# A change to a kernel

A Trainium2 kernel in Tile for eight cores. Each change is traced through the code before it is run; then its result is given, and at the end why.

## The inputs

From the reference program:

~~~python
kernel_name = 'mk_xattn_seq_d2_seqx_r2_0ebb34'
~~~

The reference program's inputs, by name, type and shape, before any split over the cores:

~~~text
x: bfloat16 [4, 2048, 512]
ctx_1024: bfloat16 [4, 77, 512]
L0_xattn_Wq: bfloat16 [512, 512]
L0_xattn_Wk: bfloat16 [512, 512]
L0_xattn_Wv: bfloat16 [512, 512]
L0_xattn_gamma_x: bfloat16 [512]
L0_xattn_beta_x: bfloat16 [512]
L0_xattn_gamma_f: bfloat16 [512]
L0_xattn_beta_f: bfloat16 [512]
L1_xattn_W_qkv: bfloat16 [1536, 512]
L1_xattn_b_qkv: bfloat16 [1536]
L1_xattn_W_o: bfloat16 [512, 512]
L1_xattn_b_o: bfloat16 [512]
L1_xattn_ln_gamma: bfloat16 [512]
L1_xattn_ln_beta: bfloat16 [512]
~~~

## The kernel

This version passes the check below.

~~~python
import numpy as np
import ml_dtypes
import concourse.bass as bass
import concourse.tile as tile
from concourse import mybir
from concourse.libnrt import (
    PhysicalAddress,
    get_dma_mask_from_physical,
    logical_to_physical_core_id,
)
BF = mybir.dt.bfloat16
F32 = mybir.dt.float32
AF = mybir.ActivationFunctionType
ALU = mybir.AluOpType
POOL = mybir.EngineType.Pool
SP = mybir.EngineType.SP
D = 512
NK = 77
SCALE = 1.0 / float(np.sqrt(32.0))
EPS = 1e-5
def input_shard_spec():
    return {}
def kernel(tc, ins, outs):
    nc = tc.nc
    out = outs[0][:, :, :].flatten_outer_dims()
    x = ins["x"][:, :, :].flatten_outer_dims()
    ctx = ins["ctx_1024"][:, :, :].flatten_outer_dims()
    out_v = out[:, :].rearrange("(r p c) d -> c p r d", r=8, p=128)
    ident_np = np.eye(128, dtype=np.float32).astype(ml_dtypes.bfloat16)
    ident_d = nc.inline_tensor(ident_np, name="ident_c")
    from contextlib import ExitStack
    with ExitStack() as es:
        const = es.enter_context(tc.tile_pool(name="const", bufs=1))
        wk = es.enter_context(tc.tile_pool(name="work", bufs=2))
        sm = es.enter_context(tc.tile_pool(name="small", bufs=4))
        ps_m = es.enter_context(tc.tile_pool(name="ps_m", bufs=2, space=bass.MemoryType.PSUM))
        ps_s = es.enter_context(tc.tile_pool(name="ps_s", bufs=4, space=bass.MemoryType.PSUM))
        ps_o = es.enter_context(tc.tile_pool(name="ps_o", bufs=2, space=bass.MemoryType.PSUM))
        pid = nc.sync.partition_id()
        def ctile(shape, name, dt=BF):
            return const.tile(shape, dt, name=name)
        ident = ctile([128, 128], "ident")
        ctx_sb = ctile([NK, D], "ctx_sb")
        prm = ctile([28, 128], "prm")
        x_sb = ctile([128, 8, D], "x_sb")
        w0 = {n: ctile([128, 4, D], n) for n in ("Wk", "Wq", "Wv")}
        wqkvT = ctile([128, 4, 3 * D], "wqkvT")
        woT = ctile([128, 4, D], "woT")
        bo = ctile([1, D], "bo")
        ones = ctile([1, 128], "ones")
        g_b = ctile([128, D], "g_b")
        b_b = ctile([128, D], "b_b")
        xr = x[bass.ds(pid * 1024, 1024), :].rearrange("(p c) d -> p c d", p=128)
        def wload(eng, n):
            eng.dma_start(out=w0[n][:], in_=ins["L0_xattn_" + n][:, :].rearrange("(j p) d -> p j d", p=128))
        def xload(c0, c1):
            nc.sync.dma_start(out=x_sb[:, c0:c1, :], in_=xr[:, c0:c1, :])
        nc.scalar.dma_start(out=ident[:], in_=ident_d[:, :])
        vecs = [("L0_xattn_gamma_f", 8), ("L0_xattn_beta_f", 12), ("L0_xattn_gamma_x", 0), ("L0_xattn_beta_x", 4)]
        for n, k in vecs:
            nc.scalar.dma_start(out=prm[k:k + 4, :], in_=ins[n][:].rearrange("(j p) -> j p", p=128))
        nc.scalar.dma_start(out=prm[16:28, :], in_=ins["L1_xattn_b_qkv"][:].rearrange("(j p) -> j p", p=128))
        nc.scalar.preload_act_table_set("natural_log_exp_and_others")
        nc.sync.dma_start(out=ctx_sb[:], in_=ctx[bass.ds((pid // 2) * NK, NK), :])
        xload(0, 2)
        wload(nc.sync, "Wk")
        wload(nc.sync, "Wq")
        xload(2, 4)
        wload(nc.sync, "Wv")
        nc.sync.dma_start_transpose(out=wqkvT[:], in_=ins["L1_xattn_W_qkv"][:, :])
        xload(4, 8)
        nc.sync.dma_start_transpose(out=woT[:], in_=ins["L1_xattn_W_o"][:, :])
        nc.sync.dma_start(out=bo[:], in_=ins["L1_xattn_b_o"][:].unsqueeze(0))
        for t, n in ((g_b, "L1_xattn_ln_gamma"), (b_b, "L1_xattn_ln_beta")):
            nc.sync.dma_start(out=t[:], in_=ins[n][:].partition_broadcast(128))
        eps_t = ctile([128, 1], "eps_t", F32)
        nc.vector.memset(eps_t[:], EPS)
        nc.vector.memset(ones[:], 1.0)
        recv = [ctile([128, 7, D], f"recv{c}") for c in range(8)]
        cK = [ctile([128, 4, 96], f"cK{l}") for l in range(2)]
        cA = [ctile([128, 4, 2, 64], f"cA{l}") for l in range(2)]
        cB = [ctile([128, 4, 4, 32], f"cB{l}") for l in range(2)]
        kT = [ctile([128, 4, 96], f"kT{l}") for l in range(2)]
        vp = [ctile([128, 4, 2, 2, 33], f"vp{l}") for l in range(2)]
        vr = [ctile([128, 4, 4, 33], f"vr{l}") for l in range(2)]
        for l in range(2):
            nc.gpsimd.memset(cK[l][:, :, NK:96], 0.0)
            nc.gpsimd.memset(kT[l][:, :, NK:96], 0.0)
            nc.gpsimd.memset(vp[l][:], 0.0)
            nc.gpsimd.memset(vr[l][:], 0.0)
            for gi in range(2):
                nc.gpsimd.memset(vp[l][64 * gi:64 * gi + 64, :, :, gi, 32], 1.0)
            for g in range(4):
                nc.gpsimd.memset(vr[l][32 * g:32 * g + 13, :, g, 32], 1.0)
        def rstd_of(mv, n, nm):
            p = mv.shape[0]
            l = sm.tile([p, n], F32, name="lnv_" + nm)
            r = sm.tile([p, n], F32, name="rstd_" + nm)
            nc.scalar.activation(out=l[:], in_=mv[:, 0:n, 1], func=AF.Ln, bias=eps_t[:p, :], scale=1.0)
            nc.scalar.activation(out=r[:], in_=l[:], func=AF.Exp, scale=-0.5)
            return r
        def ln_stats(src, mv, k):
            st = sm.tile([src.shape[0], 6], F32, name="st")
            nc.vector.bn_stats(out=st[:], in_=src)
            nc.vector.bn_aggr(out=mv[:, k, :], in_=st[:])
        def affine(eng, dst, src, g, b):
            if eng == "act":
                kw = {}
                if g is not None:
                    kw["scale"] = g
                if b is not None:
                    kw["bias"] = b
                nc.scalar.activation(out=dst, in_=src, func=AF.Identity if kw else AF.Copy, **kw)
            elif g is not None:
                nc.vector.tensor_scalar(out=dst, in0=src, scalar1=g, scalar2=b, op0=ALU.mult, op1=ALU.add)
            elif b is not None:
                nc.vector.tensor_scalar(out=dst, in0=src, scalar1=b, scalar2=None, op0=ALU.add)
            else:
                nc.vector.tensor_copy(out=dst, in_=src)
        pp = ps_m.tile([128, 28], BF, name="pp", tag="mm")
        nc.tensor.transpose(pp[:], prm[:], ident[0:28, 0:28])
        prmT = ctile([128, 28], "prmT", F32)
        nc.vector.tensor_copy(out=prmT[:], in_=pp[:])
        def col(k, j):
            return None if k is None else prmT[:, 4 * k + j:4 * k + j + 1]
        GX, BX, GF, BFc, BQ, BK, BV = range(7)
        def wsl(l, kind, j, c0, c1):
            if l == 0:
                return w0["W" + kind][:, j, c0:c1]
            o = {"q": 0, "k": D, "v": 2 * D}[kind]
            return wqkvT[:, j, o + c0:o + c1]
        def k_prep(l, eng):
            if l == 0:
                mvc = sm.tile([NK, 1, 2], F32, name="mvc")
                ln_stats(ctx_sb[:], mvc, 0)
                rc = rstd_of(mvc, 1, "c")
                src = ctile([NK, D], "fn")
                nc.vector.tensor_scalar(out=src[:], in0=ctx_sb[:], scalar1=mvc[:, 0, 0:1], scalar2=rc[:, 0:1],
                                        op0=ALU.subtract, op1=ALU.mult)
            else:
                src = ctx_sb
            pt = ps_m.tile([128, 4, NK + 1], BF, name="pt", tag="mm")
            for j in range(4):
                nc.tensor.transpose(pt[:, j, 0:NK], src[:, j * 128:(j + 1) * 128], ident[0:NK, 0:NK])
            if l == 0:
                for j in range(4):
                    affine(eng, cK[l][:, j, 0:NK], pt[:, j, 0:NK], col(GF, j), col(BFc, j))
            else:
                affine(eng, cK[l][:, :, 0:NK], pt[:, :, 0:NK], None, None)
            for gi in range(2):
                nc.gpsimd.tensor_copy(out=cA[l][:, :, gi, :], in_=cK[l][:, :, 0:64])
            for g in range(4):
                nc.gpsimd.tensor_copy(out=cB[l][:, :, g, :], in_=cK[l][:, :, 64:96])
            pk = ps_m.tile([128, 4, NK], F32, name="pk", tag="mm")
            for g in range(4):
                for j in range(4):
                    nc.tensor.matmul(pk[:, g, :], wsl(l, "k", j, g * 128, g * 128 + 128), cK[l][:, j, 0:NK],
                                     start=(j == 0), stop=(j == 3))
            if l == 0:
                affine(eng, kT[l][:, :, 0:NK], pk[:], None, None)
            else:
                for g in range(4):
                    affine(eng, kT[l][:, g, 0:NK], pk[:, g, :], None, col(BK, g))
        def v_prep(l, eng):
            pv = ps_m.tile([128, 512], F32, name="pv", tag="mm")
            for j in range(4):
                nc.tensor.matmul(pv[:], cA[l][:, j, :, :].rearrange("p a b -> p (a b)"), wsl(l, "v", j, 0, D),
                                 start=(j == 0), stop=(j == 3))
            for gi in range(2):
                rows = slice(64 * gi, 64 * gi + 64)
                affine(eng, vp[l][rows, :, :, gi, 0:32].rearrange("q r p e -> q p r e"),
                       pv[rows, :].rearrange("q (p gi r e) -> q p gi r e", p=2, gi=2, r=4)[:, :, gi, :, :], None, None)
            pw = ps_m.tile([128, 512], F32, name="pw", tag="mm")
            for j in range(4):
                nc.tensor.matmul(pw[:], cB[l][:, j, :, :].rearrange("p a b -> p (a b)"), wsl(l, "v", j, 0, D),
                                 start=(j == 0), stop=(j == 3))
            for g in range(4):
                rows = slice(32 * g, 32 * g + 32)
                affine(eng, vr[l][rows, :, g, 0:32], pw[rows, 128 * g:128 * g + 128].rearrange("q (r e) -> q r e", r=4),
                       None, None)
        NT, NC_ = 2, 4
        N = NT * 128
        PE, ACT_, DVE_ = mybir.EngineType.PE, mybir.EngineType.Activation, mybir.EngineType.DVE
        X, T, Q, PX, Y, X1, MV, FN, CT, PO = ({} for _ in range(10))
        rden = ctile([128, 2, 8, 4, 4], "rden", F32)
        def norm0(c, pool_norm):
            mv = sm.tile([128, NT, 2], F32, name="mv0")
            for t in range(NT):
                ln_stats(x_sb[:, NT * c + t, :], mv, t)
            r = rstd_of(mv, NT, "x")
            X[c] = []
            for t in range(NT):
                n = wk.tile([128, 512], BF, name=f"xn{t}", bufs=3)
                e = nc.gpsimd if pool_norm else nc.vector
                e.tensor_scalar(out=n[:], in0=x_sb[:, NT * c + t, :], scalar1=mv[:, t, 0:1],
                                scalar2=r[:, t:t + 1], op0=ALU.subtract, op1=ALU.mult)
                X[c].append(n)
        def transposed(k, srcs, g, b, engs):
            pt = ps_m.tile([128, 4, N], BF, name="ptr", tag="mm")
            for j in range(4):
                for t in range(NT):
                    nc.tensor.transpose(pt[:, j, t * 128:t * 128 + 128], srcs[t][:, j * 128:(j + 1) * 128], ident[:])
            dst = wk.tile([128, 4, N], BF, name=f"T_{k[0]}", bufs=3)
            if g is None and b is None:
                w = 4 // len(engs)
                for i, e in enumerate(engs):
                    affine(e, dst[:, i * w:i * w + w, :], pt[:, i * w:i * w + w, :], None, None)
            else:
                for j in range(4):
                    affine(engs[j], dst[:, j, :], pt[:, j, :], col(g, j), col(b, j))
            T[k] = dst
        def project(l, c, half, b, engs):
            if half == 0:
                Q[l, c] = wk.tile([128, 4, N], BF, name=f"qT{l}")
            qT, srcT = Q[l, c], T[l, c]
            g0 = 2 * half
            pq = ps_m.tile([128, 2, N], F32, name="pq", tag="mm")
            for g in range(2):
                for j in range(4):
                    o = (g0 + g) * 128
                    nc.tensor.matmul(pq[:, g, :], wsl(l, "q", j, o, o + 128), srcT[:, j, :],
                                     start=(j == 0), stop=(j == 3))
            if b is None:
                affine(engs[half], qT[:, g0:g0 + 2, :], pq[:], None, None)
            else:
                for g in range(2):
                    affine(engs[half], qT[:, g0 + g, :], pq[:, g, :], None, col(b, g0 + g))
        def scores(l, c, t):
            qT = Q[l, c]
            cs = slice(t * 128, t * 128 + 128)
            ss = [ps_s.tile([128, 3, 128], F32, name="s") for _ in range(4)]
            for p in range(2):
                for gi in range(2):
                    for r in range(4):
                        rows = slice(32 * r, 32 * r + 32)
                        nc.tensor.matmul(ss[r][64 * gi:64 * gi + 64, p, :], kT[l][rows, 2 * p + gi, 0:64],
                                         qT[rows, 2 * p + gi, cs], start=True, stop=True,
                                         tile_position=(32 * r, 64 * gi), skip_group_check=True)
            for g in range(4):
                for r in range(4):
                    rows = slice(32 * r, 32 * r + 32)
                    nc.tensor.matmul(ss[r][32 * g:32 * g + 32, 2, :], kT[l][rows, g, 64:96], qT[rows, g, cs],
                                     start=True, stop=True, tile_position=(32 * r, 32 * g), skip_group_check=True)
            P = []
            for r in range(4):
                pt = wk.tile([128, 3, 128], BF, name=f"P{r}", bufs=3)
                nc.scalar.activation(out=pt[:], in_=ss[r][:], func=AF.Exp, scale=SCALE)
                P.append(pt)
            PX[l, c, t] = P
        def values(l, c, t):
            P = PX[l, c, t]
            y = wk.tile([128, 512], BF, name=f"y{l}{t}", bufs=2)
            yv = y[:].rearrange("q (g r e) -> q r g e", g=4, r=4)
            for h in range(2):
                o = ps_o.tile([128, 2, 4, 33], F32, name="o")
                for i in range(2):
                    r = 2 * h + i
                    of = o[:, i, :, :].rearrange("q g e -> q (g e)")
                    nc.tensor.matmul(of, P[r][:, 2, :], vr[l][:, r, :, :].rearrange("q g e -> q (g e)"),
                                     start=True, stop=False, skip_group_check=True)
                    for p in range(2):
                        nc.tensor.matmul(of[:, 66 * p:66 * p + 66], P[r][:, p, :],
                                         vp[l][:, r, p, :, :].rearrange("q g e -> q (g e)"),
                                         start=False, stop=True, skip_group_check=True)
                rd = rden[:, l, NT * c + t, 2 * h:2 * h + 2, :]
                nc.vector.reciprocal(out=rd, in_=o[:, :, :, 32])
                nc.vector.tensor_tensor(out=yv[:, 2 * h:2 * h + 2, :, :], in0=o[:, :, :, 0:32],
                                        in1=rd.unsqueeze(3).broadcast_to([128, 2, 4, 32]), op=ALU.mult)
            Y[l, c, t] = y
        def add_x(c, t, e):
            z = wk.tile([128, 512], BF, name=f"x1_{t}", bufs=3)
            e.tensor_tensor(out=z[:], in0=Y[0, c, t][:], in1=x_sb[:, NT * c + t, :], op=ALU.add)
            X1[c, t] = z
        def outp(c, t):
            po = ps_m.tile([128, 512], F32, name="po", tag="mm")
            cs = slice(t * 128, (t + 1) * 128)
            nc.tensor.matmul(po[:], ones[:], bo[:], start=True, stop=False, skip_group_check=True)
            for j in range(4):
                nc.tensor.matmul(po[:], T[2, c][:, j, cs], woT[:, j, :], start=False, stop=False, skip_group_check=True)
            for j in range(4):
                nc.tensor.matmul(po[:, j * 128:j * 128 + 128], T[1, c][:, j, cs], ident[:], start=False, stop=(j == 3),
                                 skip_group_check=True)
            mv = sm.tile([128, 1, 2], F32, name="mv1")
            ln_stats(po[:], mv, 0)
            PO[c, t] = (po, mv)
        def outn(c, t):
            po, mv = PO[c, t]
            r = rstd_of(mv, 1, "f")
            n = wk.tile([128, 512], BF, name="xfn", bufs=3)
            nc.vector.tensor_scalar(out=n[:], in0=po[:], scalar1=mv[:, 0, 0:1], scalar2=r[:, 0:1],
                                    op0=ALU.subtract, op1=ALU.mult)
            FN[c, t] = n
        def outg(cc, c, t, e):
            n = FN[c, t]
            g = wk.tile([128, 512], BF, name="xfg")
            e.tensor_tensor(out=g[:], in0=n[:], in1=g_b[:], op=ALU.mult)
            f = ctile([128, 512], f"fin{NT * c + t}")
            e.tensor_tensor(out=f[:], in0=g[:], in1=b_b[:], op=ALU.add)
            deliver(cc, NT * c + t, f)
        def deliver(cc, c, f):
            nc.sync.dma_start(out=out_v[c, :, 0, :], in_=f[:])
            for arm in tc.SwitchCoreId([POOL, SP], n=256):
                rank = arm.logical % 8
                base = arm.logical - rank
                node = arm.node_id_4 & 1
                phys = [logical_to_physical_core_id(base + r, node, trn_type="TRN2") for r in range(8)]
                dst = PhysicalAddress.from_phys(phys[0])
                masks = [get_dma_mask_from_physical(phys[r], phys[0]) for r in range(8)]
                if rank == 0:
                    cc.wait_entry_barrier(synchronizes=[recv[c][:]])
                    cc.wait_inc(cc.sems[c], sum(bin(k).count("1") for k in masks[1:]), acquire=[recv[c][:]])
                    nc.sync.dma_start(out=out_v[c, :, 1:8, :], in_=recv[c][:])
                else:
                    cc.remote_dma(recv[c][:, rank - 1, :], f[:], remote_sem=cc.sems[c], pid=dst.pnc,
                                  routing_id=dst.rid, dma_engine_mask=masks[rank])
        A4, V4 = ["act"] * 4, ["dve"] * 4
        with tc.collective(replica_groups=[list(range(8))], shared_outs=[r[:] for r in recv], sems=8) as cc, \
                tc.manual_schedule(engines={PE}):
            def T0(c):
                transposed((0, c), X[c], GX, BX, V4)
            def P0(c, h):
                project(0, c, h, None, A4)
            def T1(c):
                transposed((1, c), [X1[c, t] for t in range(NT)], None, None, ["act"])
            def P1(c, h):
                project(1, c, h, BQ, A4)
            def V0(c, t):
                values(0, c, t)
                add_x(c, t, nc.vector)
            def V1(c, t):
                values(1, c, t)
            def T2(c):
                transposed((2, c), [Y[1, c, t] for t in range(NT)], None, BV, A4)
            def at(fn, c, *a):
                if 0 <= c < NC_:
                    fn(c, *a)
            norm0(0, False)
            T0(0)
            k_prep(0, "dve")
            P0(0, 0)
            P0(0, 1)
            for s in range(NC_ + 3):
                at(lambda c: scores(0, c, 0), s)
                if s == 0:
                    v_prep(0, "dve")
                if s == 1:
                    v_prep(1, "dve")
                at(lambda c: values(1, c, 1), s - 2)
                if s + 1 < NC_:
                    norm0(s + 1, False)
                    T0(s + 1)
                at(lambda c: scores(0, c, 1), s)
                at(T2, s - 2)
                at(lambda c: V0(c, 0), s)
                at(P0, s + 1 if s + 1 < NC_ else -1, 0)
                at(lambda c: scores(1, c, 0), s - 1)
                at(lambda c: V0(c, 1), s)
                at(lambda c: outp(c, 0), s - 2)
                at(P0, s + 1 if s + 1 < NC_ else -1, 1)
                at(T1, s)
                at(lambda c: outp(c, 1), s - 2)
                at(lambda c: scores(1, c, 1), s - 1)
                at(lambda c: outn(c, 0), s - 2)
                if s == 0:
                    k_prep(1, "dve")
                at(lambda c: V1(c, 0), s - 1)
                at(P1, s, 0)
                at(lambda c: outn(c, 1), s - 2)
                at(P1, s, 1)
                at(lambda c: outg(cc, c, 0, nc.vector if c == 3 else nc.gpsimd), s - 2)
                at(lambda c: outg(cc, c, 1, nc.vector if c == 3 else nc.gpsimd), s - 2)
~~~

## The check

Each version is built for the chip and then run in the instruction-level simulator with its race detector on. The run must end, and the outputs must be finite and agree with the reference within bounds. A version can fail by a data race, a semaphore race, a deadlock, NaN or inf, wrong values, a read of memory that it has not written, or a refusal by the build. The simulator fills memory that was never written with NaN and refuses most reads of bytes that still belong to an earlier tile. Tile gives a tile its slot at its first write; tiles of one tag take their slots in the order in which the code first writes them, while other ready work may be reordered; a deadlock over slots is found when the kernel is built. The race detector takes semaphore waits and drains, with what follows from them, as order. Queue order serves between TensorE's matmuls and transposes, except in the row-tile case below; on another engine it does not order a compute instruction's write after an earlier compute instruction's read, whatever the distance. It also counts as data races, when nothing orders them, two engines on one PSUM bank and 32-partition quadrant, reads included; two matmuls from different row tiles of one tiling mode into one bank and quadrant; and two Pool instructions in which different Q7 cores both read or both write the same 16 partitions, the cores being counted from each operand's start partition. A wait on an engine's compute instruction covers its earlier compute instructions. Most reads of SBUF or PSUM bytes last written under another tensor's name are refused, padding included.

## Change 1, to the kernel above

~~~diff
--- before.py
+++ after.py
@@ -41,13 +41,15 @@
             return const.tile(shape, dt, name=name)
         ident = ctile([128, 128], "ident")
         ctx_sb = ctile([NK, D], "ctx_sb")
-        prm = ctile([28, 128], "prm")
+        prm = ctile([16, 128], "prm")
+        prb = ctile([12, 128], "prb")
         x_sb = ctile([128, 8, D], "x_sb")
         w0 = {n: ctile([128, 4, D], n) for n in ("Wk", "Wq", "Wv")}
         wqkvT = ctile([128, 4, 3 * D], "wqkvT")
         woT = ctile([128, 4, D], "woT")
-        bo = ctile([1, D], "bo")
-        ones = ctile([1, 128], "ones")
+        bo_b = ctile([128, D], "bo_b")
+        bo2 = ctile([128, D], "bo2", F32)
+        warm = ctile([128, D], "warm")
         g_b = ctile([128, D], "g_b")
         b_b = ctile([128, D], "b_b")
         xr = x[bass.ds(pid * 1024, 1024), :].rearrange("(p c) d -> p c d", p=128)
@@ -59,7 +61,6 @@
         vecs = [("L0_xattn_gamma_f", 8), ("L0_xattn_beta_f", 12), ("L0_xattn_gamma_x", 0), ("L0_xattn_beta_x", 4)]
         for n, k in vecs:
             nc.scalar.dma_start(out=prm[k:k + 4, :], in_=ins[n][:].rearrange("(j p) -> j p", p=128))
-        nc.scalar.dma_start(out=prm[16:28, :], in_=ins["L1_xattn_b_qkv"][:].rearrange("(j p) -> j p", p=128))
         nc.scalar.preload_act_table_set("natural_log_exp_and_others")
         nc.sync.dma_start(out=ctx_sb[:], in_=ctx[bass.ds((pid // 2) * NK, NK), :])
         xload(0, 2)
@@ -70,12 +71,13 @@
         nc.sync.dma_start_transpose(out=wqkvT[:], in_=ins["L1_xattn_W_qkv"][:, :])
         xload(4, 8)
         nc.sync.dma_start_transpose(out=woT[:], in_=ins["L1_xattn_W_o"][:, :])
-        nc.sync.dma_start(out=bo[:], in_=ins["L1_xattn_b_o"][:].unsqueeze(0))
+        nc.sync.dma_start(out=prb[:], in_=ins["L1_xattn_b_qkv"][:].rearrange("(j p) -> j p", p=128))
+        nc.sync.dma_start(out=bo_b[:], in_=ins["L1_xattn_b_o"][:].partition_broadcast(128))
         for t, n in ((g_b, "L1_xattn_ln_gamma"), (b_b, "L1_xattn_ln_beta")):
             nc.sync.dma_start(out=t[:], in_=ins[n][:].partition_broadcast(128))
         eps_t = ctile([128, 1], "eps_t", F32)
         nc.vector.memset(eps_t[:], EPS)
-        nc.vector.memset(ones[:], 1.0)
+        nc.vector.memset(warm[:], 0.0)
         recv = [ctile([128, 7, D], f"recv{c}") for c in range(8)]
         cK = [ctile([128, 4, 96], f"cK{l}") for l in range(2)]
         cA = [ctile([128, 4, 2, 64], f"cA{l}") for l in range(2)]
@@ -117,10 +119,15 @@
                 nc.vector.tensor_scalar(out=dst, in0=src, scalar1=b, scalar2=None, op0=ALU.add)
             else:
                 nc.vector.tensor_copy(out=dst, in_=src)
-        pp = ps_m.tile([128, 28], BF, name="pp", tag="mm")
-        nc.tensor.transpose(pp[:], prm[:], ident[0:28, 0:28])
         prmT = ctile([128, 28], "prmT", F32)
-        nc.vector.tensor_copy(out=prmT[:], in_=pp[:])
+        def columns(src, n, k):
+            pp = ps_m.tile([128, 16], BF, name="pp", tag="mm")
+            nc.tensor.transpose(pp[:, 0:n], src[:], ident[0:n, 0:n])
+            nc.vector.tensor_copy(out=prmT[:, k:k + n], in_=pp[:, 0:n])
+        def warmup(n):
+            for _ in range(n):
+                w = ps_m.tile([128, 512], F32, name="warm_ps", tag="mm")
+                nc.tensor.matmul(w[:], warm[:, 0:128], warm[:], start=True, stop=True)
         def col(k, j):
             return None if k is None else prmT[:, 4 * k + j:4 * k + j + 1]
         GX, BX, GF, BFc, BQ, BK, BV = range(7)
@@ -129,28 +136,29 @@
                 return w0["W" + kind][:, j, c0:c1]
             o = {"q": 0, "k": D, "v": 2 * D}[kind]
             return wqkvT[:, j, o + c0:o + c1]
-        def k_prep(l, eng):
-            if l == 0:
-                mvc = sm.tile([NK, 1, 2], F32, name="mvc")
-                ln_stats(ctx_sb[:], mvc, 0)
-                rc = rstd_of(mvc, 1, "c")
-                src = ctile([NK, D], "fn")
-                nc.vector.tensor_scalar(out=src[:], in0=ctx_sb[:], scalar1=mvc[:, 0, 0:1], scalar2=rc[:, 0:1],
-                                        op0=ALU.subtract, op1=ALU.mult)
-            else:
-                src = ctx_sb
+        fn = ctile([NK, D], "fn")
+        def c_norm():
+            mvc = sm.tile([NK, 1, 2], F32, name="mvc")
+            ln_stats(ctx_sb[:], mvc, 0)
+            rc = rstd_of(mvc, 1, "c")
+            nc.vector.tensor_scalar(out=fn[:], in0=ctx_sb[:], scalar1=mvc[:, 0, 0:1], scalar2=rc[:, 0:1],
+                                    op0=ALU.subtract, op1=ALU.mult)
+        def c_prep(l):
+            src = ctx_sb if l else fn
             pt = ps_m.tile([128, 4, NK + 1], BF, name="pt", tag="mm")
             for j in range(4):
                 nc.tensor.transpose(pt[:, j, 0:NK], src[:, j * 128:(j + 1) * 128], ident[0:NK, 0:NK])
             if l == 0:
                 for j in range(4):
-                    affine(eng, cK[l][:, j, 0:NK], pt[:, j, 0:NK], col(GF, j), col(BFc, j))
+                    affine("dve" if j % 2 else "act", cK[l][:, j, 0:NK], pt[:, j, 0:NK], col(GF, j), col(BFc, j))
             else:
-                affine(eng, cK[l][:, :, 0:NK], pt[:, :, 0:NK], None, None)
+                affine("dve", cK[l][:, :, 0:NK], pt[:, :, 0:NK], None, None)
+        def c_copies(l):
             for gi in range(2):
                 nc.gpsimd.tensor_copy(out=cA[l][:, :, gi, :], in_=cK[l][:, :, 0:64])
             for g in range(4):
                 nc.gpsimd.tensor_copy(out=cB[l][:, :, g, :], in_=cK[l][:, :, 64:96])
+        def k_prep(l, eng):
             pk = ps_m.tile([128, 4, NK], F32, name="pk", tag="mm")
             for g in range(4):
                 for j in range(4):
@@ -181,7 +189,7 @@
         NT, NC_ = 2, 4
         N = NT * 128
         PE, ACT_, DVE_ = mybir.EngineType.PE, mybir.EngineType.Activation, mybir.EngineType.DVE
-        X, T, Q, PX, Y, X1, MV, FN, CT, PO = ({} for _ in range(10))
+        X, T, Q, PX, Y, X1, XB, FN, CT, PO = ({} for _ in range(10))
         rden = ctile([128, 2, 8, 4, 4], "rden", F32)
         def norm0(c, pool_norm):
             mv = sm.tile([128, NT, 2], F32, name="mv0")
@@ -268,26 +276,40 @@
                                         in1=rd.unsqueeze(3).broadcast_to([128, 2, 4, 32]), op=ALU.mult)
             Y[l, c, t] = y
         def add_x(c, t, e):
-            z = wk.tile([128, 512], BF, name=f"x1_{t}", bufs=3)
+            z = wk.tile([128, 512], BF, name=f"x1_{t}", bufs=4)
             e.tensor_tensor(out=z[:], in0=Y[0, c, t][:], in1=x_sb[:, NT * c + t, :], op=ALU.add)
             X1[c, t] = z
+        def add_b(c, t):
+            z = X1[c, t]
+            zb = wk.tile([128, 512], BF, name=f"x1b_{t}", bufs=3)
+            nc.gpsimd.tensor_tensor(out=zb[:], in0=z[:], in1=bo2[:], op=ALU.add)
+            XB[c, t] = zb
+        def bias_o():
+            bvb = ctile([128, 4, 128], "bvb")
+            for j in range(4):
+                nc.vector.tensor_copy(out=bvb[:, j, :], in_=col(BV, j).broadcast_to([128, 128]))
+            pb = ps_m.tile([128, 512], F32, name="pb", tag="mm")
+            for j in range(4):
+                nc.tensor.matmul(pb[:], bvb[:, j, :], woT[:, j, :], start=(j == 0), stop=(j == 3))
+            nc.vector.tensor_tensor(out=bo2[:], in0=pb[:], in1=bo_b[:], op=ALU.add)
+        def T2(c, t):
+            pt = ps_m.tile([128, 4, 128], BF, name="pt2", tag="mm")
+            for j in range(4):
+                nc.tensor.transpose(pt[:, j, :], Y[1, c, t][:, j * 128:(j + 1) * 128], ident[:])
+            dst = wk.tile([128, 4, 128], BF, name="T2", bufs=3)
+            affine("act", dst[:], pt[:], None, None)
+            CT[c, t] = dst
         def outp(c, t):
             po = ps_m.tile([128, 512], F32, name="po", tag="mm")
-            cs = slice(t * 128, (t + 1) * 128)
-            nc.tensor.matmul(po[:], ones[:], bo[:], start=True, stop=False, skip_group_check=True)
-            for j in range(4):
-                nc.tensor.matmul(po[:], T[2, c][:, j, cs], woT[:, j, :], start=False, stop=False, skip_group_check=True)
-            for j in range(4):
-                nc.tensor.matmul(po[:, j * 128:j * 128 + 128], T[1, c][:, j, cs], ident[:], start=False, stop=(j == 3),
-                                 skip_group_check=True)
+            for j in range(4):
+                nc.tensor.matmul(po[:], CT[c, t][:, j, :], woT[:, j, :], start=(j == 0), stop=(j == 3))
+            xf = wk.tile([128, 512], BF, name="xf", bufs=3)
+            nc.vector.tensor_tensor(out=xf[:], in0=po[:], in1=XB[c, t][:], op=ALU.add)
             mv = sm.tile([128, 1, 2], F32, name="mv1")
-            ln_stats(po[:], mv, 0)
-            PO[c, t] = (po, mv)
-        def outn(c, t):
-            po, mv = PO[c, t]
+            ln_stats(xf[:], mv, 0)
             r = rstd_of(mv, 1, "f")
             n = wk.tile([128, 512], BF, name="xfn", bufs=3)
-            nc.vector.tensor_scalar(out=n[:], in0=po[:], scalar1=mv[:, 0, 0:1], scalar2=r[:, 0:1],
+            nc.vector.tensor_scalar(out=n[:], in0=xf[:], scalar1=mv[:, 0, 0:1], scalar2=r[:, 0:1],
                                     op0=ALU.subtract, op1=ALU.mult)
             FN[c, t] = n
         def outg(cc, c, t, e):
@@ -317,7 +339,7 @@
         with tc.collective(replica_groups=[list(range(8))], shared_outs=[r[:] for r in recv], sems=8) as cc, \
                 tc.manual_schedule(engines={PE}):
             def T0(c):
-                transposed((0, c), X[c], GX, BX, V4)
+                transposed((0, c), X[c], GX, BX, ["act", "dve", "act", "dve"] if c == 0 else V4)
             def P0(c, h):
                 project(0, c, h, None, A4)
             def T1(c):
@@ -329,43 +351,56 @@
                 add_x(c, t, nc.vector)
             def V1(c, t):
                 values(1, c, t)
-            def T2(c):
-                transposed((2, c), [Y[1, c, t] for t in range(NT)], None, BV, A4)
-            def at(fn, c, *a):
-                if 0 <= c < NC_:
-                    fn(c, *a)
+            def S0(c, t):
+                scores(0, c, t)
+            def S1(c, t):
+                scores(1, c, t)
+            def O(c, t):
+                add_b(c, t)
+                outp(c, t)
+                outg(cc, c, t, nc.vector if c == 3 else nc.gpsimd)
+            warmup(12)
+            c_norm()
             norm0(0, False)
+            columns(prm, 16, 0)
+            c_prep(0)
             T0(0)
             k_prep(0, "dve")
-            P0(0, 0)
-            P0(0, 1)
-            for s in range(NC_ + 3):
-                at(lambda c: scores(0, c, 0), s)
-                if s == 0:
-                    v_prep(0, "dve")
-                if s == 1:
-                    v_prep(1, "dve")
-                at(lambda c: values(1, c, 1), s - 2)
-                if s + 1 < NC_:
-                    norm0(s + 1, False)
-                    T0(s + 1)
-                at(lambda c: scores(0, c, 1), s)
-                at(T2, s - 2)
-                at(lambda c: V0(c, 0), s)
-                at(P0, s + 1 if s + 1 < NC_ else -1, 0)
-                at(lambda c: scores(1, c, 0), s - 1)
-                at(lambda c: V0(c, 1), s)
-                at(lambda c: outp(c, 0), s - 2)
-                at(P0, s + 1 if s + 1 < NC_ else -1, 1)
-                at(T1, s)
-                at(lambda c: outp(c, 1), s - 2)
-                at(lambda c: scores(1, c, 1), s - 1)
-                at(lambda c: outn(c, 0), s - 2)
-                if s == 0:
-                    k_prep(1, "dve")
-                at(lambda c: V1(c, 0), s - 1)
-                at(P1, s, 0)
-                at(lambda c: outn(c, 1), s - 2)
-                at(P1, s, 1)
-                at(lambda c: outg(cc, c, 0, nc.vector if c == 3 else nc.gpsimd), s - 2)
-                at(lambda c: outg(cc, c, 1, nc.vector if c == 3 else nc.gpsimd), s - 2)
+            c_copies(0)
+            P0(0, 0); P0(0, 1)
+            norm0(1, True)
+            S0(0, 0)
+            c_prep(1); v_prep(0, "dve")
+            S0(0, 1)
+            c_copies(1)
+            T0(1); V0(0, 0); P0(1, 0); V0(0, 1); P0(1, 1)
+            norm0(2, True)
+            S0(1, 0)
+            columns(prb, 12, 16)
+            T1(0); k_prep(1, "dve")
+            S0(1, 1)
+            P1(0, 0); P1(0, 1); V0(1, 0); v_prep(1, "dve")
+            S1(0, 0)
+            T0(2); bias_o(); V0(1, 1); P0(2, 0)
+            S1(0, 1)
+            P0(2, 1); T1(1); V1(0, 0); norm0(3, True)
+            S0(2, 0)
+            P1(1, 0); V1(0, 1); T2(0, 0); P1(1, 1)
+            S0(2, 1)
+            V0(2, 0); O(0, 0); T2(0, 1)
+            S1(1, 0)
+            T0(3); V0(2, 1); O(0, 1); P0(3, 0)
+            S1(1, 1)
+            P0(3, 1); T1(2); V1(1, 0)
+            S0(3, 0)
+            P1(2, 0); V1(1, 1); T2(1, 0); P1(2, 1)
+            S0(3, 1)
+            V0(3, 0); O(1, 0); T2(1, 1)
+            S1(2, 0)
+            V0(3, 1); O(1, 1)
+            S1(2, 1)
+            T1(3); V1(2, 0); P1(3, 0); P1(3, 1)
+            S1(3, 0)
+            V1(2, 1); T2(2, 0)
+            S1(3, 1)
+            V1(3, 0); O(2, 0); T2(2, 1); T2(3, 0); V1(3, 1); O(3, 0); O(2, 1); T2(3, 1); O(3, 1)
~~~

### Trace

1. Diff in order.
 - `prm` shrinks to 16 rows; `prb` [12,128] is added.
 - `bo` and `ones` give way to `bo_b` (bf16), `bo2` (F32) and `warm`.
 - The `b_qkv` load moves to the sync queue, into `prb`; `b_o` loads broadcast into `bo_b`.
 - `columns` and `warmup` use tag "mm".
 - The old `k_prep` splits into `c_norm`, `c_prep`, `c_copies` and `k_prep`; layer 0's `c_prep` alternates ACT and DVE.
 - `x1_{t}` gets bufs=4. New tags: `x1b_{t}` (3), `T2` (3), `xf` (3).
 - `bias_o` is added, `T2` is per tile, and `outp` absorbs `outn`.
 - The schedule is written out by hand, and `norm0` runs on Pool for c=1..3.

2. Parameter columns. `columns(prm, 16, 0)` fills prmT 0:16 and `columns(prb, 12, 16)` fills 16:28. `col` reads 4*k+j: GX 0, BX 4, GF 8, BFc 12, BQ 16, BK 20, BV 24. The four vectors loaded into `prm` sit at rows 0, 4, 8 and 12, and the 12 rows of `b_qkv` give q, k, v. The indices match. First uses: `c_prep(0)` and `T0(0)` follow the first call; `k_prep(1)` (BK), `P1(0,0)` (BQ) and `bias_o` (BV) follow the second. The transposes write 16 and 12 bf16 columns, both even, into pp [128,16], and the copy reads only `pp[:, 0:n]`.

3. Warmup. `nc.vector.memset(warm[:], 0.0)` writes the whole operand first. Twelve tiles of 512 F32 take one bank each and alternate over the two "mm" slots, with no reader. Do successive writes to one slot race? They are TensorE writes with all 128 rows, so no different row tiles are involved and queue order serves.

4. Mixed engines on one PSUM tile. In `c_prep(0)`, `affine("dve" if j % 2 else "act", ...)` has ACT read pt[:,0], DVE pt[:,1], and so on, all in one bank; `T0(0)` does the same on `ptr`, 4*256*2 = 2048 bytes. The Trainium skill's PSUM page makes read against read on one bank and quadrant a collision. Could ACT and DVE overlap here? Tile's bank tracker serializes any same-bank pair of two engines within a tensor, and each `pt` is one tensor. That closes the race at a cost in time. The ACT form with `scale=g, bias=b` takes [128,1] F32 pointers, which ACTIVATE allows.

5. Context copies. `c_copies(0)` reads cK[0] columns 0:64 and 64:96. Columns 0:77 come from `c_prep(0)`, 77:96 from the memset. `v_prep(0)` comes after `c_copies(0)`, and `v_prep(1)` after `c_copies(1)`. `k_prep(1)` comes after `c_prep(1)`. The transposes write 77 columns, an odd count whose zeroed half-word falls on the spare column 77 of `NK + 1`. `fn` is written by `c_norm` before `c_prep(0)` reads it.

6. PE order is manual, so each producer must precede its consumer.
 - T1(0) follows V0(0,0) and V0(0,1); P1(0) follows T1(0); S1(0,0) follows P1(0,1).
 - P0(2,1) precedes S0(2,0), and P0(3,1) precedes S0(3,0).
 - T1(1) follows V0(1,1); T1(2) follows V0(2,1); T1(3) follows V0(3,1).
 - T2(0,0) follows V1(0,0); T2(0,1) follows V1(0,1); T2(1,1) follows V1(1,1).
 - At the tail V1(3,0), O(2,0), T2(2,1), T2(3,0), V1(3,1), O(3,0), O(2,1), T2(3,1), O(3,1): every CT exists before its O.
 No PE instruction needs a later one.

7. Slots.
 - P{r}, 3: S0(0,0) and S0(0,1) are held until V0(0,*). At S1(0,0) the live sets are (0,1,1) and (1,0,0); at S0(2,0), (1,0,1) and (0,2,0); at S1(3,1), (1,3,0) and (1,3,1). At most two are live.
 - qT0, 2: P0(2,0) needs Q[0,0], last read in S0(0,1), earlier. P0(3,0) needs Q[0,1], last read in S0(1,1), earlier.
 - qT1, 2: P1(2,0) needs S1(0,1) and P1(3,0) needs S1(1,1), both earlier.
 - y1{t}, 2: V1(2,0) follows T2(0,0); V1(3,1) reuses the slot of c=1, freed by T2(1,1).
 - `x1_{t}`, 4: four chunks, never reused, so `add_b` reading X1 late is harmless.
 - `T2`, 3: at most two live, (2,1) and (3,0).
 - "mm", 2: `po` is freed by the `xf` add, which needs XB, which needs X1 and bo2. bo2's `pb` comes long before, and no awaited value needs a later PE instruction.

8. PSUM space: ps_m 2, ps_s 4, ps_o 2, eight banks. pq is 2*256*4 = 2048 bytes, po and pb 2048, pt2 1024.

9. SBUF, per partition. Const is about 122 KiB, led by recv 56, weights 28, x_sb 8 and fin 8. Work: xn 6, T_0 and T_1 12, qT 8, P 9, y 8, x1 8, x1b 6, T2 3, xf 3, xfn 3, xfg 2, or 68 KiB. With the small pool the sum is near 192 KiB against about 208. It fits with more than 5 KiB to spare.

10. Algebra of the output bias. Before, bv was added to Y's transpose, giving (y+bv)·Wo + bo + x1. Now `pb` accumulates `bvb[:, j, :]` against `woT[:, j, :]` over four j; each output row is bv·Wo, since `bvb` repeats column j over 128 free positions. Then bo2 = pb + bo_b and xf = po + (x1 + bo2). The value is the same. XB and xf are rounded to bf16 before the norm, an error of the order of the bf16 output's own. `start=(j == 0)` on po and pb clears each bank first.

11. Operand rules. `add_b` on Pool has z, bo2 and zb all in SBUF, so no PSUM operand. `norm0(c, True)` on Pool reads x_sb, mv and r, all SBUF. The `xf` and `bo2` adds have one PSUM input each, as VectorE allows. All start at partition 0, so quadrants match, and Q7 cores keep their own partitions, so no cross-core overlap arises among the added Pool instructions.

12. DMA and delivery. `bo_b` and `prb` are written whole before `bias_o` and `columns` read them, and Tile generates those waits. Delivery order is now 0,1,2,3,4,6,5,7, the same on all cores; each index has its own `cc.sems[c]`, `recv[c]` and `fin`. Could rank 0's wait on index 6 before 5 block? The other cores' arms contain only their send, and none waits on rank 0's result, so every increment comes. Later Pool work behind a waiting rank 0 is merely delayed.

13. Removed names: `bo`, `ones`, `outn`, `at` and `T[2, c]` have no remaining reader.

14. Weighing: no step reached a failure. The riskiest new access is the alternation of ACT and DVE on one bank in `c_prep(0)` and `T0(0)`, closed by Tile's same-bank serialization within the single `pt` tensor. Next is the hand-written PE order against two-deep tags, closed by the counts of step 7. The version is expected to pass.

Verdict before the run: it passes the check (chance of passing: 85 in 100).

### Result

The version passed the check.

## Why change 1 passed

A near version read memory that it had not written, or went out of bounds:

~~~text
concourse.bass_interp.WorkerFailure: Worker process crashed during simulation: 1 (exit code 1), 2 (exit code 1), 3 (exit code 1), 4 (exit code 1), 5 (exit code 1), 6 (exit code 1), 7 (exit code 1), 8 (exit code 1)
Worker 1 raised RuntimeError: Attempt to read data for sbuf tensor bo2_125 (id: 17) accessed memory that's uninitialized
(The other workers' errors are in this exception's `raised`, and on stderr.)
~~~

From that version to this one:

~~~diff
--- before.py
+++ after.py
@@ -277,7 +277,9 @@
             Y[l, c, t] = y
         def add_x(c, t, e):
-            z = wk.tile([128, 512], BF, name=f"x1_{t}", bufs=3)
+            z = wk.tile([128, 512], BF, name=f"x1_{t}", bufs=4)
             e.tensor_tensor(out=z[:], in0=Y[0, c, t][:], in1=x_sb[:, NT * c + t, :], op=ALU.add)
             X1[c, t] = z
+        def add_b(c, t):
+            z = X1[c, t]
             zb = wk.tile([128, 512], BF, name=f"x1b_{t}", bufs=3)
             nc.gpsimd.tensor_tensor(out=zb[:], in0=z[:], in1=bo2[:], op=ALU.add)
@@ -355,4 +357,5 @@
                 scores(1, c, t)
             def O(c, t):
+                add_b(c, t)
                 outp(c, t)
                 outg(cc, c, t, nc.vector if c == 3 else nc.gpsimd)
~~~

The place most likely to break is `bo2`, which is written only inside `bias_o()`. The schedule calls `V0(0, 0)`, `V0(0, 1)` and `V0(1, 0)` before `bias_o()`.

In the near version `add_x` itself held the `nc.gpsimd.tensor_tensor(... in1=bo2[:] ...)` line, so those three calls read `bo2` before any write. A read written ahead of its producer has nothing to wait for. The message names exactly that tensor: `bo2_125` "accessed memory that's uninitialized". Which of the three reads tripped first is likely the earliest; the message does not say.

This version moves the add to `add_b`, called only from `O`, and the first call, `O(0, 0)`, stands after `bias_o()`. Every `bo2` read then follows its write in code order, and Tile orders the pair. `bias_o` in turn finds `prmT` ready, since `columns(prb, 12, 16)` stands earlier.

Keeping z alive until `O` needs slots: `bufs=4` covers the four chunks per `x1_{t}` tag, so none is reused. The deciding rule, that an elementwise add's read of an SBUF tile before the tile's first write is refused, comes from the check and the message.

On a chip. No chip run of this version is shown, and a pass in the simulator leaves that open.

The trace in hindsight. The forecast was right. Step 7 holds the deciding fact, "bo2's `pb` comes long before", but only as a slot argument. Step 14 ranked the ACT and DVE alternation riskiest and never noted that three `V0` calls precede `bias_o()`.

Step 12 is false in "Later Pool work behind a waiting rank 0 is merely delayed": `cc.wait_inc`, as called here, executes nothing and holds no engine; later accesses to the acquired `recv[c]` wait. Step 10 is loose in "clears each bank first": the first matmul of a group clears the bank's written bits, not its data.

Recounted and correct: 122 and 68 KiB, at most two live P sets, delivery order 0,1,2,3,4,6,5,7. The pass settles the one-bank reads and the slot order for the checker.

To carry over. When a late-computed constant is folded into an elementwise add under a hand-written schedule, list every call that reads it and confirm that each stands after the call that writes it; then recount the slots of tiles whose last read moved later.
